# A change to a kernel

A Trainium2 kernel in raw Bass. Each change is traced through the code before it is run; then its result is given, and at the end why.

## The reference

~~~python
import numpy as np
import jax
import jax.numpy as jnp
def _softmax(x, axis=-1):
    return jax.nn.softmax(x, axis=axis)
def _gelu(x):
    return jax.nn.gelu(x, approximate=True)
def _silu(x):
    return jax.nn.silu(x)
def _sigmoid(x):
    return jax.nn.sigmoid(x)
def _layernorm(x, axis=-1, eps=1e-05):
    m = jnp.mean(x, axis=axis, keepdims=True)
    v = jnp.var(x, axis=axis, keepdims=True)
    return (x - m) / jnp.sqrt(v + eps)
def _scatter_add(tgt, idx, src, axis=0):
    return tgt.at[idx].add(src)
def _segment_sum(src, seg, n):
    return jax.ops.segment_sum(src, seg, n)
kernel_name = 'mk_adj_preln_d1_adj_r2_42ec4a'
def setup_inputs(seed: int=0):
    np.random.seed(seed)
    _w = jnp.asarray
    def _rec_inputs():
        import jax
        import jax.numpy as jnp
        _gk = jax.random.key(seed)
        x = -0.001003 + 1 * jax.random.normal(jax.random.fold_in(_gk, 1), (6144, 128), jnp.float32)
        _a = jax.random.bernoulli(jax.random.fold_in(_gk, 2), 0.000651042, (6144, 6144))
        adj = _a.astype(jnp.int32)
        return (x, adj)
    x, adj = _rec_inputs()
    def _L0_gnn_setup():
        import jax, jax.numpy as jnp
        import numpy as np
        M = 6144
        N = 6144
        D = 128
        TEMPERATURE = 0.07
        NEG_PAD = jnp.float32(-2 ** 32 + 1)
        key = jax.random.key(seed)
        k1, k2, k3, k4 = jax.random.split(key, 4)
        xx_anchor = jax.random.normal(k1, (M, D), dtype=jnp.float32)
        inp = jax.random.normal(k2, (N, D), dtype=jnp.float32)
        adj = (jax.random.uniform(k3, (M, N)) < 0.002).astype(jnp.int32)
        limit = jnp.sqrt(6.0 / (D + D)).astype(jnp.float32)
        weight = jax.random.uniform(k4, (D, D), minval=-limit, maxval=limit, dtype=jnp.float32)
        return {'xx_anchor': xx_anchor, 'input': inp, 'adj': adj, 'weight': weight}
    _L0_gnn_all = _L0_gnn_setup()
    _L0_gnn_in = {k: v for k, v in _L0_gnn_all.items() if k in ('input', 'weight')}
    del _L0_gnn_all
    return {'x': x, 'adj': adj, 'L0_gnn_input': _L0_gnn_in['input'], 'L0_gnn_weight': _L0_gnn_in['weight']}
def reference(x, adj, L0_gnn_input, L0_gnn_weight):
    import jax
    import jax.numpy as jnp
    def _L0_gnn_ref(xx_anchor, input, adj, weight):
        import jax, jax.numpy as jnp
        import numpy as np
        M = 6144
        N = 6144
        D = 128
        TEMPERATURE = 0.07
        NEG_PAD = jnp.float32(-2 ** 32 + 1)
        anchor_adj = jnp.einsum('md,de,ne->mn', xx_anchor, weight, input)
        scores = jnp.where(adj > 0, anchor_adj, NEG_PAD)
        atten = jax.nn.softmax(scores / TEMPERATURE, axis=1)
        return atten @ input
    h = jnp.maximum(_layernorm(x, axis=-1), 0.0)
    x = x + _L0_gnn_ref(h, L0_gnn_input, adj, L0_gnn_weight)
    return x
_drawn_inputs = setup_inputs
def setup_inputs(seed=0):
    import zlib
    import numpy as np
    out = dict(_drawn_inputs(seed))
    spreads = {}
    factors = {}
    for name, (base, spread) in spreads.items():
        noise = np.random.default_rng([zlib.crc32(name.encode()), seed]).standard_normal(out[name].shape)
        drawn = base * np.exp(spread * noise) if base else spread * noise
        out[name] = jnp.asarray(drawn.astype(out[name].dtype))
    for name, factor in factors.items():
        out[name] = (out[name] * factor).astype(out[name].dtype)
    return out
~~~

## The kernel

This version passes the check below. Parts that the changes do not touch are left out, as marked.

~~~python
import concourse.bass as bass
from concourse import mybir
from contextlib import ExitStack
def gnn_masked_attention_kernel(
    nc: bass.Bass,
    x: bass.AP,
    adj: bass.AP,
    nodes: bass.AP,
    weight: bass.AP,
    out: bass.AP,
):
    fp32 = mybir.dt.float32
    bf16 = mybir.dt.bfloat16
    fp16 = mybir.dt.float16
    int32 = mybir.dt.int32
    ALU = mybir.AluOpType
    ACT = mybir.ActivationFunctionType
    AX = mybir.AxisListType
    M, D = x.shape
    N = nodes.shape[0]
    P = 128
    TILES = M // P
    BLOCKS = N // P
    TURN = 512
    TURNS = N // TURN
    PER_TURN = TURN // P
    SCORE = 1024
    SCORES = N // SCORE
    CONV = 2048
    CONVS = N // CONV
    PER_CONV = CONV // SCORE
    PER_EXP = SCORE // TURN
    NODE_PARTS = N // 1024
    NODE_PART = BLOCKS // NODE_PARTS
    PARTS = 4
    PART = BLOCKS // PARTS
    PART_TURNS = TURNS // PARTS
    EXPONENT = 0xFF << 23
    NODES_TOP = 14
    LEAST_FIELD = 16
    EPS = 1e-5
    H_SCALE = 2.0 ** 12
    Y_TOP = 14
    LEAST_Y_FIELD = 101
    ABSENT = 2.0 ** 64
    TEMPERATURE = 0.07
    LOWEST = -3.0e38
    BANKS = 3
    CYCLES = 3
    CYCLE = 4
    P_TURN = {0: 0, 1: 1, 4: 2, 5: 3, 8: 4, 9: 5}
    MULTIPLIED = (2, 3, 6, 7, 10, 11)
    S_AT = {2: (1, 4), 3: (1, 5), 6: (2, 0), 7: (2, 1), 10: (2, 2), 11: (2, 3)}
    P_AT = ((0, 3), (0, 5), (1, 1))
    D_AT = ((0, 4), (1, 0), (1, 2))
    D_HALVES = 6
    P_TURNS = 6
    SUMS = 9
    EARLY = 4
    HEAD = 3
    TAIL = 5
    LAST = TILES - 1
    adj_v = adj.rearrange("(t p) n -> t p n", p=P)
    x_v = x.rearrange("(t p) d -> t p d", p=P)
    out_v = out.rearrange("(t p) d -> t p d", p=P)
    nodes_v = nodes.rearrange("(j g p b) d -> j p g (b d)", g=1024 // TURN, p=P, b=PER_TURN)
    ctx = ExitStack()
    with ctx:
        def sb(name, shape, dt):
            return ctx.enter_context(nc.sbuf_tensor(name, shape, dt))
        def pb(name, shape, dt):
            return ctx.enter_context(nc.psum_tensor(name, shape, dt))
        def sem(name):
            return ctx.enter_context(nc.semaphore(name))
        yT_hi = sb("yT_hi", [P, N], fp16)
        yT_lo = sb("yT_lo", [P, N], fp16)
        v = sb("v", [P, BLOCKS, 2, D], fp16)
        nodes_raw = sb("nodes_raw", [P, BLOCKS, D], fp32)
        probs = sb("probs", [P, 2, N], fp32)
        adj_i = sb("adj_i", [P, CONVS, CONV], int32)
        absent = sb("absent", [P, CONVS, CONV], bf16)
        present = sb("present", [P, 2, CONV], bf16)
# ... lines 83 to 91 left out
        fin_a = sb("fin_a", [P, 2, D], fp32)
        fin = sb("fin", [P, 2, D], fp32)
        ident = sb("ident", [P, P], fp32)
        w = sb("w", [P, D], fp32)
        wT = sb("wT", [P, D], fp32)
        minus_half = sb("minus_half", [P, 1], fp32)
        stats = sb("stats", [P, 2, 6], fp32)
        mean_var = sb("mean_var", [P, 2, 2], fp32)
        var_eps = sb("var_eps", [P, 2, 1], fp32)
        rstd = sb("rstd", [P, 2, 1], fp32)
        chunk_max = sb("chunk_max", [P, 2, SCORES], fp32)
        row_max = sb("row_max", [P, 2, 1], fp32)
        neg_max = sb("neg_max", [P, 2, 1], fp32)
# ... lines 105 to 115 left out
        scale = scale_bits[:, :].bitcast(fp32)
        unscale = unscale_bits[:, :].bitcast(fp32)
        w_sum = sb("w_sum", [P, 1], fp32)
        w_top = sb("w_top", [P, 1], fp32)
# ... lines 120 to 124 left out
        y_scale = y_scale_bits[:, :].bitcast(fp32)
# ... lines 126 to 128 left out
        spread_nodes = sb("spread_nodes", [P, P], fp32)
        nodesT = probs[:, 1, :]
        ps_s = [pb(f"ps_s{i}", [P, SCORE], fp32) for i in range(2)]
        ps_t = [pb(f"ps_t{i}", [P, TURN], fp32) for i in range(BANKS)]
        ps_o = pb("ps_o", [P, 512], fp32)
        nodes_bank = [ps_s[i][:, TURN:2 * TURN] for i in range(2)]
        y_bank = ps_t + [ps_o]
        Y_BANKS = BANKS + 1
        top_areas = [ps_t[0][:, 0:P], ps_o[:, 0:P]]
        w_in = sem("w_in")
        nodes_in = [sem(f"nodes_in{i}") for i in range(NODE_PARTS)]
        x_ln_in = [sem(f"x_ln_in{i}") for i in range(2)]
        x_res_in = [sem(f"x_res_in{i}") for i in range(2)]
        adj_in = [sem(f"adj_in{i}") for i in range(CONVS)]
        stored = [sem(f"stored{i}") for i in range(2)]
        ident_zero = sem("ident_zero")
        ident_done = sem("ident_done")
        half_done = sem("half_done")
        present_done = sem("present_done")
        absent_done = sem("absent_done")
        stats_done = sem("stats_done")
        aggr_done = sem("aggr_done")
        var_done = sem("var_done")
        rstd_done = sem("rstd_done")
        h_done = sem("h_done")
        h_turned = sem("h_turned")
        hT_hi_done = sem("hT_hi_done")
        hT_lo_done = sem("hT_lo_done")
        turned = sem("turned")
        w_turned = sem("w_turned")
        wT_done = sem("wT_done")
        nodes_turned = sem("nodes_turned")
        nodesT_done = sem("nodesT_done")
# ... lines 162 to 165 left out
        w_spread = sem("w_spread")
        w_sums_turned = sem("w_sums_turned")
        w_top_done = sem("w_top_done")
        nodes_spread = sem("nodes_spread")
        nodes_tops_turned = sem("nodes_tops_turned")
        y_bound_done = sem("y_bound_done")
        y_steps = sem("y_steps")
        scale_steps = sem("scale_steps")
        turn_freed = sem("turn_freed")
        y_made = sem("y_made")
        y_hi_done = sem("y_hi_done")
        y_lo_done = sem("y_lo_done")
        v_hi_done = sem("v_hi_done")
        v_lo_done = sem("v_lo_done")
        v_scaled = sem("v_scaled")
        v_last_done = sem("v_last_done")
        scores_made = sem("scores_made")
        masked = sem("masked")
        max_done = sem("max_done")
        neg_max_done = sem("neg_max_done")
        exp_done = sem("exp_done")
        exp_d_done = sem("exp_d_done")
# ... lines 188 to 199 left out
        def loads(u, s):
            return u * 8 + (16 - 8 * s)
        def evac(t, n, at=None):
            if at == LAST and n >= 8:
                n -= 2
            return t * TURNS + (n + 1 + EARLY)
        def high(t, n, at=None):
            return t * TURNS + (n - CYCLE + 3 + EARLY) if at == LAST and n >= 0 else evac(t, n)
        def has(at, ahead):
            return at is None or at + ahead < TILES
        def steps(eng, step):
            for t in range(HEAD):
                step(t, t % 2, t)
            with eng.Fori(HEAD, TILES - TAIL, 2) as i:
                step(i, 1, None)
                step(i + 1, 0, None)
            for t in range(TILES - TAIL, TILES):
                step(t, t % 2, t)
        block = ctx.enter_context(nc.Block())
        @block.sync
        def _(sp):
            def load_x(u, s):
                sp.dma_start(x_ln[:, s, :], x_v[u]).then_inc(x_ln_in[s], 16)
            def load_adj(u, c):
                sp.dma_start(adj_i[:, c, :], adj_v[u][:, c * CONV:(c + 1) * CONV]).then_inc(adj_in[c], 16)
            sp.dma_start(w[:, :], weight).then_inc(w_in, 16)
            for i in range(NODE_PARTS):
                blocks = slice(i * NODE_PART, (i + 1) * NODE_PART)
                sp.dma_start(nodes_raw[:, blocks, :].rearrange("p (g b) d -> p g (b d)", b=PER_TURN), nodes_v[i])\
                    .then_inc(nodes_in[i], 16)
            for c in range(CONVS):
                load_adj(0, c)
            sp.dma_start(x_res[:, 0, :], x_v[0]).then_inc(x_res_in[0], 16)
            for u in range(2, 4):
                sp.wait_ge(h_done, u - 1)
                load_x(u, u % 2)
            def early_adj(n):
                sp.wait_ge(present_done, n + 1)
                load_adj(n // CONVS + 1, n % CONVS)
            for n in range(2 * CONVS - 1):
                early_adj(n)
            def turn_d(u, c, g, count):
                d = c + g
                sp.wait_ge(turn_freed, count)
                sp.sem_inc(sp_waited, 1)
                if not (isinstance(u, int) and u == 0):
                    sp.wait_ge(pv_done, u * TURNS + (2 * c + g + 1 - TURNS))
                sp.sem_inc(sp_waited, 1)
                sp.dma_start_transpose(pT_dma[:, d, :, :], split[:, d % BANKS, :, :].rearrange("p s n -> p (s n)"))\
                    .then_inc(turned_in[d], 16)
            for g in range(2):
                turn_d(0, 0, g, g + 1)
            early_adj(2 * CONVS - 1)
            def step(t, par, at):
                def next_adj(c):
                    if has(at, 3):
                        sp.wait_ge(present_done, t * CONVS + (2 * CONVS + c + 1))
                        load_adj(t + 3, c)
                for g in range(2):
                    turn_d(t, 2, g, evac(t, g - 2))
                next_adj(0)
                for g in range(2):
                    turn_d(t, 4, g, evac(t, 2 + g))
                next_adj(1)
                if has(at, 4):
                    sp.wait_ge(h_done, t + 3)
                    load_x(t + 4, par)
                if has(at, 1):
                    for g in range(2):
                        turn_d(t + 1, 0, g, evac(t, 6 + g))
                next_adj(2)
                if has(at, 1):
                    if at != 0:
                        sp.wait_ge(fin_done, t)
                    s = 1 - par
                    sp.dma_start(x_res[:, s, :], x_v[t + 1]).then_inc(x_res_in[s], 16)
            steps(sp, step)
        @block.gpsimd
        def _(pool):
            nc.gpsimd.memset(ident[:, :], 0.0).then_inc(ident_zero, 1)
            nc.gpsimd.memset(minus_half[:, :], -0.5).then_inc(half_done, 1)
            pool.wait_ge(ident_zero, 1)
            nc.gpsimd.affine_select(out=ident[:, :], in_=ident[:, :], compare_op=ALU.not_equal, fill=1.0,
                                    base=0, pattern=[[-1, P]], channel_multiplier=1).then_inc(ident_done, 1)
            pool.wait_ge(half_done, 1)
            def make_h(u, s, free):
                pool.wait_ge(aggr_done, u + 1)
                pool.sem_inc(pool_waited, 1)
                nc.gpsimd.tensor_scalar(var_eps[:, s, :], mean_var[:, s, 1:2], EPS, H_SCALE ** -2, ALU.add, ALU.mult)\
                    .then_inc(var_done, 1)
                pool.wait_ge(var_done, u + 1)
                nc.gpsimd.tensor_tensor(rstd[:, s, :], var_eps[:, s, :], minus_half[:, :], ALU.pow)\
                    .then_inc(rstd_done, 1)
                pool.wait_ge(rstd_done, u + 1)
                if free:
                    pool.wait_ge(h_turned, u - 1)
                pool.sem_inc(pool_waited, 1)
                nc.gpsimd.tensor_scalar(h[:, s, :], x_ln[:, s, :], mean_var[:, s, 0:1], rstd[:, s, :],
                                        ALU.subtract, ALU.mult).then_inc(h_done, 1)
            def convert(u, s, c, free):
                flags = present[:, (s + c) % 2, :]
                pool.wait_ge(adj_in[c], u * 16 + 16)
                if not (isinstance(u, int) and u == 0 and c < 2):
                    pool.wait_ge(absent_done, u * CONVS + (c - 1))
                pool.sem_inc(pool_waited, 1)
                nc.gpsimd.tensor_scalar(flags, adj_i[:, c, :], 1.0, 0.0, ALU.min, ALU.max).then_inc(present_done, 1)
                pool.wait_ge(present_done, u * CONVS + c + 1)
                if free:
                    pool.wait_ge(masked, u * SCORES + (PER_CONV * (c + 1) - SCORES))
                pool.sem_inc(pool_waited, 1)
                nc.gpsimd.tensor_scalar(absent[:, c, :].rearrange("q (g b p) -> q g b p", b=PER_TURN, p=P),
                                        flags.rearrange("q (g p b) -> q g b p", b=PER_TURN, p=P),
                                        -ABSENT, ABSENT, ALU.mult, ALU.add).then_inc(absent_done, 1)
            make_h(0, 0, False)
            make_h(1, 1, False)
            for c in range(CONVS):
                convert(0, 0, c, False)
            make_h(2, 0, True)
            for c in range(CONVS):
                convert(1, 1, c, True)
            convert(2, 0, 0, True)
            blocks = slice((PARTS - 1) * PART, PARTS * PART)
            pool.wait_ge(scale_steps, 4)
            pool.wait_ge(v_hi_done, PARTS)
            nc.gpsimd.tensor_scalar(nodes_raw[:, blocks, :], nodes_raw[:, blocks, :], scale, 1.0, ALU.mult, ALU.mult)\
                .then_inc(v_scaled, 1)
            pool.wait_ge(v_scaled, 1)
            nc.gpsimd.tensor_tensor(v[:, blocks, 1, :], nodes_raw[:, blocks, :], v[:, blocks, 0, :], ALU.subtract)\
                .then_inc(v_last_done, 1)
            def step(t, par, at):
                if has(at, 2):
                    convert(t + 2, par, 1, True)
                    convert(t + 2, par, 2, True)
                if has(at, 3):
                    make_h(t + 3, 1 - par, True)
                    convert(t + 3, 1 - par, 0, True)
            steps(pool, step)
        @block.scalar
        def _(act):
            def hi_h(u, s):
                act.wait_ge(h_turned, u + 1)
                if not (isinstance(u, int) and u < 2):
                    act.wait_ge(scores_made, u * SCORES - SCORES)
                nc.scalar.activation(hT_hi[:, s, :], ps_s[s if isinstance(u, int) and u < 2 else 0][:, 0:P],
                                     ACT.Relu).then_inc(hT_hi_done, 1)
            def exp_p(u, s, c):
                act.wait_ge(neg_max_done, u + 1)
                part = probs[:, s, c * SCORE:(c + 1) * SCORE]
                nc.scalar.activation(part, part, ACT.Exp, bias=neg_max[:, s, :], scale=exp_scale[:, :],
                                     accum_out=chunk_sum[:, s, c // 2:c // 2 + 1]).then_inc(exp_done, 1)
            def exp_d(u, s, c, g, n, free):
                d = c + g
                col = (2 * c + g) * TURN
                act.wait_ge(neg_max_done, u + 1)
                if free is not None:
                    act.wait_ge(turn_freed, free)
                nc.scalar.activation(ps_t[n % BANKS][:, :], probs[:, s, col:col + TURN], ACT.Exp,
                                     bias=neg_max[:, s, :], scale=exp_scale[:, :],
                                     accum_out=chunk_sum[:, s, 3 + d:4 + d]).then_inc(exp_d_done, 1)
            def hi_d(u, c, g, n):
                d = c + g
                act.wait_ge(exp_d_done, u * D_HALVES + (d + 1))
                if d >= BANKS:
                    act.wait_ge(turned_in[d - BANKS], u * 16 + 16)
                elif not (isinstance(u, int) and u == 0):
                    act.wait_ge(turned_in[d + BANKS], u * 16)
                nc.scalar.activation(split[:, d % BANKS, 0, :], ps_t[n % BANKS][:, :], ACT.Copy)\
                    .then_inc(hi_done, 1)
            def v_hi(i):
                if i == 0:
                    act.wait_ge(scale_steps, 4)
                blocks = slice(i * PART, (i + 1) * PART)
                nc.scalar.activation(v[:, blocks, 0, :], nodes_raw[:, blocks, :], ACT.Copy, scale=scale)\
                    .then_inc(v_hi_done, 1)
            def hi_p(t, k, at):
                if at == LAST:
                    return
                p = P_TURN[k]
                act.wait_ge(turned, t * P_TURNS + (p + 1))
                if p >= BANKS:
                    act.wait_ge(pv_done, t * TURNS + (MULTIPLIED[p - BANKS] + 1))
                elif at != 0:
                    act.wait_ge(pv_done, t * TURNS + (MULTIPLIED[p + BANKS] + 1 - TURNS))
                nc.scalar.activation(pT_hi[:, p % BANKS, :], ps_t[k % BANKS][:, :], ACT.Copy).then_inc(hi_done, 1)
            for u in range(2):
                act.dma_start(x_ln[:, u, :], x_v[u]).then_inc(x_ln_in[u], 16)
            for k in range(TURNS):
                act.wait_ge(nodes_turned, k + 1)
                nc.scalar.activation(nodesT[:, k * TURN:(k + 1) * TURN], nodes_bank[k % 2], ACT.Copy)\
                    .then_inc(nodesT_done, 1)
                if k == 7:
                    for u in range(2):
                        hi_h(u, u)
            act.wait_ge(y_steps, 3)
            for k in range(TURNS):
                act.wait_ge(y_made, k + 1)
                nc.scalar.activation(yT_hi[:, k * TURN:(k + 1) * TURN], y_bank[k % Y_BANKS][:, :], ACT.Copy,
                                     scale=y_scale).then_inc(y_hi_done, 1)
                if k >= 5 and k % 2 == 1:
                    v_hi((k - 5) // 2)
            for g in range(2):
                exp_d(0, 0, 0, g, g - 4, None)
            for g in range(2):
                hi_d(0, 0, g, g - 4)
            exp_p(0, 0, 1)
            for g in range(2):
                exp_d(0, 0, 2, g, g - 2, 1 if g else None)
            for g in range(2):
                hi_d(0, 2, g, g - 2)
            def step(t, par, at):
                nxt = 1 - par
                for z in range(CYCLES):
                    hi_p(t, CYCLE * z, at)
                    ahead, c = P_AT[z]
                    if has(at, ahead):
                        exp_p(t + ahead, (par + ahead) % 2, c)
                    hi_p(t, CYCLE * z + 1, at)
                    if z == 0 and at != 0:
                        act.wait_ge(fin_done, t)
                        act.dma_start(out_v[t - 1], fin[:, nxt, :]).then_inc(stored[nxt], 16)
                    ahead, c = D_AT[z]
                    if has(at, ahead):
                        s = (par + ahead) % 2
                        for g in range(2):
                            n = CYCLE * z + 2 + g
                            exp_d(t + ahead, s, c, g, n, evac(t, n - BANKS))
                        if z == 0 and has(at, 2):
                            hi_h(t + 2, par)
                        for g in range(2):
                            hi_d(t + ahead, c, g, CYCLE * z + 2 + g)
                    elif z == 0 and has(at, 2):
                        hi_h(t + 2, par)
            steps(act, step)
            act.wait_ge(fin_done, TILES)
            last = (TILES - 1) % 2
            act.dma_start(out_v[TILES - 1], fin[:, last, :]).then_inc(stored[last], 16)
            for s in range(2):
                act.wait_ge(stored[s], 16 * (TILES // 2))
        @block.vector
        def _(dve):
            def x_stats(u, s):
                dve.wait_ge(x_ln_in[s], loads(u, s))
                nc.vector.bn_stats(stats[:, s, :], x_ln[:, s, :]).then_inc(stats_done, 1)
                dve.wait_ge(stats_done, u + 1)
                dve.sem_inc(dve_waited, 1)
                nc.vector.bn_aggr(mean_var[:, s, :], stats[:, s, :]).then_inc(aggr_done, 1)
            def lo_h(u, s, area):
                dve.wait_ge(hT_hi_done, u + 1)
                nc.vector.scalar_tensor_tensor(out=hT_lo[:, s, :], in0=area[:, 0:P], scalar=0.0,
                                               in1=hT_hi[:, s, :], op0=ALU.max, op1=ALU.subtract)\
                    .then_inc(hT_lo_done, 1)
            def mask(u, s, j):
                dve.wait_ge(absent_done, u * CONVS + (j // PER_CONV + 1))
                dve.wait_ge(scores_made, u * SCORES + (j + 1))
                dve.sem_inc(dve_waited, 1)
                c, part = j // PER_CONV, j % PER_CONV
                nc.vector.tensor_tensor_reduce(
                    out=probs[:, s, j * SCORE:(j + 1) * SCORE],
                    in0=ps_s[j % 2][:, :], in1=absent[:, c, part * SCORE:(part + 1) * SCORE],
                    scale=1.0, scalar=LOWEST, op0=ALU.subtract, op1=ALU.max,
                    accum_out=chunk_max[:, s, j:j + 1]).then_inc(masked, 1)
            def find_max(u, s):
                dve.wait_ge(masked, u * SCORES + SCORES)
                nc.vector.tensor_reduce(row_max[:, s, :], chunk_max[:, s, :], AX.X, ALU.max).then_inc(max_done, 1)
                dve.wait_ge(max_done, u + 1)
                nc.vector.tensor_scalar(neg_max[:, s, :], row_max[:, s, :], exp_scale[:, :], -1.0, ALU.mult, ALU.mult)\
                    .then_inc(neg_max_done, 1)
            def lo_p(t, k, at):
                n, p = k, P_TURN[k]
                if at == LAST:
                    dve.wait_ge(turned, t * P_TURNS + (p + 1))
                    dve.wait_ge(pv_done, t * TURNS + (MULTIPLIED[p - BANKS] + 1 - (0 if p >= BANKS else TURNS)))
                    nc.vector.tensor_copy(pT_hi[:, p % BANKS, :], ps_t[n % BANKS][:, :]).then_inc(last_hi_done, 1)
                    dve.wait_ge(last_hi_done, p + 1)
                else:
                    dve.wait_ge(hi_done, evac(t, n, at))
                nc.vector.tensor_tensor(pT_lo[:, p % BANKS, :], ps_t[n % BANKS][:, :], pT_hi[:, p % BANKS, :],
                                        ALU.subtract).then_inc(turn_freed, 1)
            def lo_d(c, g, n, count):
                d = c + g
                dve.wait_ge(hi_done, count)
                nc.vector.tensor_tensor(split[:, d % BANKS, 1, :], ps_t[n % BANKS][:, :], split[:, d % BANKS, 0, :],
                                        ALU.subtract).then_inc(turn_freed, 1)
            def invert_sum(u, s):
                dve.wait_ge(exp_done, u * 3 + 3)
                dve.wait_ge(exp_d_done, u * D_HALVES + D_HALVES)
                nc.vector.reduce_sum(row_sum[:, s, :], chunk_sum[:, s, :], AX.X).then_inc(sum_done, 1)
                dve.wait_ge(sum_done, u + 1)
                nc.vector.reciprocal(recip[:, s, :], row_sum[:, s, :]).then_inc(recip_done, 1)
                dve.wait_ge(recip_done, u + 1)
                nc.vector.tensor_scalar(inv_sum[:, s, :], recip[:, s, :], unscale, None, ALU.mult)\
                    .then_inc(inv_done, 1)
            def finish(u, s, free):
                dve.wait_ge(inv_done, u + 1)
                dve.wait_ge(x_res_in[s], loads(u, s))
                dve.wait_ge(pv_done, u * TURNS + TURNS)
                nc.vector.scalar_tensor_tensor(out=fin_a[:, s, :], in0=ps_o[:, 0:D], scalar=inv_sum[:, s, :],
                                               in1=x_res[:, s, :], op0=ALU.mult, op1=ALU.add)\
                    .then_inc(fin_a_done, 1)
                dve.wait_ge(fin_a_done, u + 1)
                if free:
                    dve.wait_ge(stored[s], loads(u - 2, s))
                nc.vector.scalar_tensor_tensor(out=fin[:, s, :], in0=ps_o[:, D:2 * D], scalar=inv_sum[:, s, :],
                                               in1=fin_a[:, s, :], op0=ALU.mult, op1=ALU.add)\
                    .then_inc(fin_done, 1)
            def y_lo(k):
                dve.wait_ge(y_hi_done, k + 1)
                cols = slice(k * TURN, (k + 1) * TURN)
                nc.vector.scalar_tensor_tensor(out=yT_lo[:, cols], in0=y_bank[k % Y_BANKS][:, :], scalar=y_scale,
                                               in1=yT_hi[:, cols], op0=ALU.mult, op1=ALU.subtract)\
                    .then_inc(y_lo_done, 1)
            def v_lo(i):
                dve.wait_ge(v_hi_done, i + 1)
                dve.wait_ge(scale_steps, 4)
                blocks = slice(i * PART, (i + 1) * PART)
                nc.vector.scalar_tensor_tensor(out=v[:, blocks, 1, :], in0=nodes_raw[:, blocks, :], scalar=scale,
                                               in1=v[:, blocks, 0, :], op0=ALU.mult, op1=ALU.subtract)\
                    .then_inc(v_lo_done, 1)
            def y_scales():
                dve.wait_ge(w_top_done, 1)
                dve.wait_ge(nodes_top_done, 1)
                nc.vector.tensor_tensor(y_bound[:, :], nodes_top[:, :], w_top[:, :], ALU.mult)\
                    .then_inc(y_bound_done, 1)
                dve.wait_ge(y_bound_done, 1)
                nc.vector.tensor_scalar(y_field[:, :], y_bound[:, :].bitcast(int32), EXPONENT, None,
                                        ALU.bitwise_and).then_inc(y_steps, 1)
                dve.wait_ge(y_steps, 1)
                nc.vector.tensor_scalar(y_down[:, :], y_field[:, :], float(LEAST_Y_FIELD << 23),
                                        float((2 * 127 + Y_TOP) << 23), ALU.max, ALU.subtract).then_inc(y_steps, 1)
                dve.wait_ge(y_steps, 2)
                nc.vector.tensor_scalar(y_scale_bits[:, :], y_down[:, :], -1.0, None, ALU.mult).then_inc(y_steps, 1)
                nc.vector.tensor_scalar(y_unscale_bits[:, :], y_field[:, :], float(LEAST_Y_FIELD << 23),
                                        float(Y_TOP << 23), ALU.max, ALU.subtract).then_inc(y_steps, 1)
                dve.wait_ge(y_steps, 4)
                nc.vector.tensor_scalar(exp_scale[:, :], y_unscale, 1.0 / (H_SCALE * TEMPERATURE), None, ALU.mult)\
                    .then_inc(y_steps, 1)
            def nodes_scale():
                nc.vector.tensor_scalar(field[:, :], nodes_top[:, :].bitcast(int32), EXPONENT, None,
                                        ALU.bitwise_and).then_inc(scale_steps, 1)
                dve.wait_ge(scale_steps, 1)
                nc.vector.tensor_scalar(down[:, :], field[:, :], float(LEAST_FIELD << 23),
                                        float((2 * 127 + NODES_TOP) << 23), ALU.max, ALU.subtract)\
                    .then_inc(scale_steps, 1)
                nc.vector.tensor_scalar(unscale_bits[:, :], field[:, :], float(LEAST_FIELD << 23),
                                        float(NODES_TOP << 23), ALU.max, ALU.subtract).then_inc(scale_steps, 1)
                dve.wait_ge(scale_steps, 3)
                nc.vector.tensor_scalar(scale_bits[:, :], down[:, :], -1.0, None, ALU.mult)\
                    .then_inc(scale_steps, 1)
            def find_part_max(i):
                dve.wait_ge(nodes_in[i], 16)
                nc.vector.tensor_reduce(part_max[:, i:i + 1], nodes_raw[:, i * NODE_PART:(i + 1) * NODE_PART, :], AX.XY,
                                        ALU.max, apply_absolute_value=True).then_inc(part_max_done, 1)
            dve.wait_ge(w_in, 16)
            nc.vector.tensor_reduce(w_sum[:, :], w[:, :], AX.X, ALU.add, apply_absolute_value=True)\
# ... lines 554 to 556 left out
            nc.vector.tensor_scalar(spread_w[:, :], ident[:, :], 0.0, w_sum[:, :], ALU.mult, ALU.add)\
                .then_inc(w_spread, 1)
            dve.wait_ge(w_turned, 1)
            nc.vector.tensor_copy(wT[:, :], ps_o[:, 0:D]).then_inc(wT_done, 1)
            x_stats(0, 0)
            x_stats(1, 1)
            dve.wait_ge(w_sums_turned, 1)
            nc.vector.tensor_reduce(w_top[:, :], top_areas[0], AX.X, ALU.max).then_inc(w_top_done, 1)
            for i in range(NODE_PARTS):
                find_part_max(i)
            dve.wait_ge(part_max_done, NODE_PARTS)
            nc.vector.reduce_max(nodes_max[:, :], part_max[:, :], AX.X).then_inc(nodes_max_done, 1)
            dve.wait_ge(nodes_max_done, 1)
            nc.vector.tensor_scalar(spread_nodes[:, :], ident[:, :], 0.0, nodes_max[:, :], ALU.mult, ALU.add)\
                .then_inc(nodes_spread, 1)
            for u in range(2):
                lo_h(u, u, ps_s[u])
            dve.wait_ge(nodes_tops_turned, 1)
            nc.vector.tensor_reduce(nodes_top[:, :], top_areas[1], AX.X, ALU.max).then_inc(nodes_top_done, 1)
            y_scales()
            for k in range(TURNS):
                y_lo(k)
                if k == 1:
                    nodes_scale()
                if k == 7:
                    x_stats(2, 0)
                if k >= 5 and k % 2 == 1:
# ... lines 584 to 586 left out
            find_max(0, 0)
            for j in range(2):
                mask(1, 1, j)
            for g in range(2):
                lo_d(0, g, g - 4, g + 1)
            mask(1, 1, 2)
            v_lo(0)
            mask(1, 1, 3)
            def step(t, par, at):
                nxt = 1 - par
                if at != 0:
                    finish(t - 1, nxt, at is None or at > 2)
                for z in range(CYCLES):
                    ahead, c = ((0, 2), (0, 4), (1, 0))[z]
                    if has(at, ahead):
                        for g in range(2):
                            n = CYCLE * z - 2 + g
                            lo_d(c, g, n, high(t, n, at))
                    lo_p(t, CYCLE * z, at)
                    for q in range(2):
                        ahead, j = S_AT[CYCLE * z + 2 + q]
                        if has(at, ahead):
                            mask(t + ahead, (par + ahead) % 2, j)
                            if j == SCORES - 1:
                                if has(at, 2):
                                    lo_h(t + 2, par, ps_s[0])
                                find_max(t + ahead, (par + ahead) % 2)
                        if q == 0:
                            lo_p(t, CYCLE * z + 1, at)
                            if z == 1 and has(at, 3):
                                x_stats(t + 3, nxt)
                            if z == 2:
                                invert_sum(t, par)
                            if at == 0 and z < 2:
                                v_lo(1 + z)
            steps(dve, step)
            finish(TILES - 1, (TILES - 1) % 2, True)
        @block.tensor
        def _(pe):
            def turn_h(u, s, area):
                pe.wait_ge(h_done, u + 1)
                nc.tensor.transpose(area[:, 0:P], h[:, s, :], ident[:, :]).then_inc(h_turned, 1)
            def score(s, j, i):
                part, y, q = ((hT_hi, yT_hi, 0), (hT_hi, yT_lo, 0), (hT_hi, yT_hi, 1), (hT_hi, yT_lo, 1),
# ... lines 631 to 636 left out
            def scores_ready(u, j):
                if not (isinstance(u, int) and u == 0 and j < 2):
                    pe.wait_ge(masked, u * SCORES + (j - 1))
            def turn(t, par, k, at):
                if k % 2 == 0:
                    pe.wait_ge(exp_done, t * 3 + (P_TURN[k] // 2 + 1))
                pe.wait_ge(turn_freed, evac(t, 5 if at == TILES - 1 and k == 9 else k - BANKS))
                for b in range(PER_TURN):
                    col = (k + 2) * TURN + b * P
                    made = nc.tensor.transpose(ps_t[k % BANKS][:, b * P:(b + 1) * P], probs[:, par, col:col + P],
                                               ident[:, :])
                made.then_inc(turned, 1)
            def product(t, par, k, at):
                if at == 0 and k % PART_TURNS == 0:
                    if k // PART_TURNS == PARTS - 1:
                        pe.wait_ge(v_last_done, 1)
                    else:
                        pe.wait_ge(v_lo_done, k // PART_TURNS + 1)
                if k in MULTIPLIED:
                    p = MULTIPLIED.index(k)
                    pe.wait_ge(turn_freed, evac(t, k - 2, at))
                    hi = [pT_hi[:, p % BANKS, b * P:(b + 1) * P] for b in range(PER_TURN)]
                    lo = [pT_lo[:, p % BANKS, b * P:(b + 1) * P] for b in range(PER_TURN)]
                else:
                    d = k // CYCLE * 2 + k % 2
                    pe.wait_ge(turned_in[d], t * 16 + 16)
                    hi = [pT_dma[:, d, b, :] for b in range(PER_TURN)]
                    lo = [pT_dma[:, d, PER_TURN + b, :] for b in range(PER_TURN)]
                area = ps_o
                for b in range(PER_TURN):
                    blk = k * PER_TURN + b
                    nc.tensor.matmul(area[:, 0:2 * D], hi[b], v[:, blk, :, :].rearrange("p s d -> p (s d)"),
                                     start=(blk == 0), stop=(blk == BLOCKS - 1), skip_group_check=True)
                    made = nc.tensor.matmul(area[:, 0:D], lo[b], v[:, blk, 0, :],
                                            start=False, stop=(blk == BLOCKS - 1), skip_group_check=True)
                made.then_inc(pv_done, 1)
            pe.wait_ge(ident_done, 1)
            pe.wait_ge(w_in, 16)
            nc.tensor.transpose(ps_o[:, 0:D], w[:, :], ident[:, :]).then_inc(w_turned, 1)
            pe.wait_ge(w_spread, 1)
            nc.tensor.transpose(top_areas[0], spread_w[:, :], ident[:, :]).then_inc(w_sums_turned, 1)
            def make_y(k):
                pe.wait_ge(nodesT_done, k + 1)
                if k == 0:
                    pe.wait_ge(wT_done, 1)
                    pe.wait_ge(w_top_done, 1)
                if k >= Y_BANKS:
                    pe.wait_ge(y_lo_done, k - Y_BANKS + 1)
                nc.tensor.matmul(y_bank[k % Y_BANKS][:, :], wT[:, :], nodesT[:, k * TURN:(k + 1) * TURN],
                                 start=True, stop=True).then_inc(y_made, 1)
            for k in range(TURNS):
                if k % 2 == 0:
                    pe.wait_ge(nodes_in[k // 2], 16)
                if k >= 2:
                    pe.wait_ge(nodesT_done, k - 1)
                for b in range(PER_TURN):
                    made = nc.tensor.transpose(nodes_bank[k % 2][:, b * P:(b + 1) * P],
                                               nodes_raw[:, k * PER_TURN + b, :], ident[:, :])
                made.then_inc(nodes_turned, 1)
                if k == 7:
                    for u in range(2):
                        turn_h(u, u, ps_s[u])
                if k in (3, 7):
                    make_y(k // 4)
            pe.wait_ge(nodes_spread, 1)
            nc.tensor.transpose(top_areas[1], spread_nodes[:, :], ident[:, :]).then_inc(nodes_tops_turned, 1)
            make_y(2)
            pe.wait_ge(nodes_top_done, 1)
            make_y(3)
            pe.wait_ge(hT_lo_done, 2)
            pe.wait_ge(nodesT_done, TURNS)
            def first_scores(j):
                pe.wait_ge(y_lo_done, 2 * (j + 1))
                scores_ready(0, j)
                for i in range(6):
                    score(0, j, i)
            for k in range(Y_BANKS, TURNS):
                make_y(k)
                if k % 2 == 1:
# ... lines 716 to 722 left out
            def scores(t, par, k, at):
                ahead, j = S_AT[k]
                if has(at, ahead):
                    scores_ready(t + ahead, j)
                    if j == 0:
                        pe.wait_ge(hT_lo_done, t + 3)
                    for i in range(6):
                        score((par + ahead) % 2, j, i)
            def step(t, par, at):
                for z in range(CYCLES):
                    k = CYCLE * z
                    turn(t, par, k, at)
                    scores(t, par, k + 2, at)
                    turn(t, par, k + 1, at)
                    if z == 0 and at != 0:
                        pe.wait_ge(fin_done, t)
                    for q in range(2):
                        product(t, par, k + q, at)
                    scores(t, par, k + 3, at)
                    if z == 0 and has(at, 2):
                        pe.wait_ge(masked, t * SCORES + (SCORES + 5))
                        turn_h(t + 2, par, ps_s[0])
                    for q in range(2, CYCLE):
                        product(t, par, k + q, at)
            steps(pe, step)
_INS = ["x", "adj", "L0_gnn_input", "L0_gnn_weight"]
def kernel(**inputs):
# ... lines 750 to 755 left out
    for name in _INS:
        a = _np.ascontiguousarray(inputs[name])
        arrays[f"in_{name}_dram"] = a
        args.append(nc.dram_tensor(f"in_{name}_dram", a.shape, _mybir.dt.from_np(a.dtype), kind="ExternalInput").ap())
    shape = inputs["x"].shape
    args.append(nc.dram_tensor("out_0_dram", shape, _mybir.dt.float32, kind="ExternalOutput").ap())
# ... lines 762 to 765 left out
~~~

## The check

Each version is built for the chip and then run in the instruction-level simulator with its race detector on. The run must end, and the outputs must be finite and agree with the reference within bounds. A version can fail by a data race, a semaphore race, a deadlock, NaN or inf, wrong values, a read of memory that it has not written, or a refusal by the build. The simulator fills memory that was never written with NaN and refuses most reads of bytes that still belong to an earlier tile.

## Change 1, to the kernel above

~~~diff
--- before.py
+++ after.py
@@ -57,6 +57,8 @@
     P_TURNS = 6
     SUMS = 9
     EARLY = 4
+    V_POOL = (0, 3)
+    V_VECTOR = (1, 2)
     HEAD = 3
     TAIL = 5
     LAST = TILES - 1
@@ -95,6 +97,7 @@
         w = sb("w", [P, D], fp32)
         wT = sb("wT", [P, D], fp32)
         minus_half = sb("minus_half", [P, 1], fp32)
+        absent_top = sb("absent_top", [P, 1], fp32)
         stats = sb("stats", [P, 2, 6], fp32)
         mean_var = sb("mean_var", [P, 2, 2], fp32)
         var_eps = sb("var_eps", [P, 2, 1], fp32)
@@ -134,7 +137,7 @@
         nodes_bank = [ps_s[i][:, TURN:2 * TURN] for i in range(2)]
         y_bank = ps_t + [ps_o]
         Y_BANKS = BANKS + 1
-        top_areas = [ps_t[0][:, 0:P], ps_o[:, 0:P]]
+        top_areas = [ps_o[:, 2 * P:3 * P], ps_o[:, 0:P]]
         w_in = sem("w_in")
         nodes_in = [sem(f"nodes_in{i}") for i in range(NODE_PARTS)]
         x_ln_in = [sem(f"x_ln_in{i}") for i in range(2)]
@@ -144,8 +147,10 @@
         ident_zero = sem("ident_zero")
         ident_done = sem("ident_done")
         half_done = sem("half_done")
+        top_set = sem("top_set")
         present_done = sem("present_done")
         absent_done = sem("absent_done")
+        absent_early_done = sem("absent_early_done")
         stats_done = sem("stats_done")
         aggr_done = sem("aggr_done")
         var_done = sem("var_done")
@@ -178,7 +183,7 @@
         v_hi_done = sem("v_hi_done")
         v_lo_done = sem("v_lo_done")
         v_scaled = sem("v_scaled")
-        v_last_done = sem("v_last_done")
+        v_lo_pool_done = sem("v_lo_pool_done")
         scores_made = sem("scores_made")
         masked = sem("masked")
         max_done = sem("max_done")
@@ -205,6 +210,10 @@
             return t * TURNS + (n + 1 + EARLY)
         def high(t, n, at=None):
             return t * TURNS + (n - CYCLE + 3 + EARLY) if at == LAST and n >= 0 else evac(t, n)
+        def by_block(part):
+            return part.rearrange("q (g b p) -> q g b p", b=PER_TURN, p=P)
+        def by_row(part):
+            return part.rearrange("q (g p b) -> q g b p", b=PER_TURN, p=P)
         def has(at, ahead):
             return at is None or at + ahead < TILES
         def steps(eng, step):
@@ -278,6 +287,7 @@
         def _(pool):
             nc.gpsimd.memset(ident[:, :], 0.0).then_inc(ident_zero, 1)
             nc.gpsimd.memset(minus_half[:, :], -0.5).then_inc(half_done, 1)
+            nc.gpsimd.memset(absent_top[:, :], ABSENT).then_inc(top_set, 1)
             pool.wait_ge(ident_zero, 1)
             nc.gpsimd.affine_select(out=ident[:, :], in_=ident[:, :], compare_op=ALU.not_equal, fill=1.0,
                                     base=0, pattern=[[-1, P]], channel_multiplier=1).then_inc(ident_done, 1)
@@ -296,36 +306,54 @@
                 pool.sem_inc(pool_waited, 1)
                 nc.gpsimd.tensor_scalar(h[:, s, :], x_ln[:, s, :], mean_var[:, s, 0:1], rstd[:, s, :],
                                         ALU.subtract, ALU.mult).then_inc(h_done, 1)
-            def convert(u, s, c, free):
-                flags = present[:, (s + c) % 2, :]
+            def flags(s, c):
+                return present[:, (s + c) % 2, :]
+            def find_present(u, s, c):
                 pool.wait_ge(adj_in[c], u * 16 + 16)
-                if not (isinstance(u, int) and u == 0 and c < 2):
-                    pool.wait_ge(absent_done, u * CONVS + (c - 1))
+                if not (isinstance(u, int) and u < 2):
+                    pool.wait_ge(absent_done, u * CONVS + (c - 2))
                 pool.sem_inc(pool_waited, 1)
-                nc.gpsimd.tensor_scalar(flags, adj_i[:, c, :], 1.0, 0.0, ALU.min, ALU.max).then_inc(present_done, 1)
+                nc.gpsimd.tensor_scalar(flags(s, c), adj_i[:, c, :], 1.0, 0.0, ALU.min, ALU.max)\
+                    .then_inc(present_done, 1)
+            def make_absent(u, s, c, free):
                 pool.wait_ge(present_done, u * CONVS + c + 1)
                 if free:
                     pool.wait_ge(masked, u * SCORES + (PER_CONV * (c + 1) - SCORES))
                 pool.sem_inc(pool_waited, 1)
-                nc.gpsimd.tensor_scalar(absent[:, c, :].rearrange("q (g b p) -> q g b p", b=PER_TURN, p=P),
-                                        flags.rearrange("q (g p b) -> q g b p", b=PER_TURN, p=P),
-                                        -ABSENT, ABSENT, ALU.mult, ALU.add).then_inc(absent_done, 1)
+                nc.gpsimd.tensor_scalar(by_block(absent[:, c, :]), by_row(flags(s, c)), -ABSENT, ABSENT,
+                                        ALU.mult, ALU.add).then_inc(absent_done, 1)
+            def convert(u, s, c, free):
+                find_present(u, s, c)
+                make_absent(u, s, c, free)
+            def v_lo_pool(n):
+                i = V_POOL[n]
+                blocks = slice(i * PART, (i + 1) * PART)
+                pool.wait_ge(scale_steps, 4)
+                pool.wait_ge(v_hi_done, i + 1)
+                nc.gpsimd.tensor_scalar(nodes_raw[:, blocks, :], nodes_raw[:, blocks, :], scale, 1.0,
+                                        ALU.mult, ALU.mult).then_inc(v_scaled, 1)
+                pool.wait_ge(v_scaled, n + 1)
+                nc.gpsimd.tensor_tensor(v[:, blocks, 1, :], nodes_raw[:, blocks, :], v[:, blocks, 0, :], ALU.subtract)\
+                    .then_inc(v_lo_pool_done, 1)
             make_h(0, 0, False)
             make_h(1, 1, False)
             for c in range(CONVS):
+                if c == 2:
+                    pool.wait_ge(absent_done, 1)
                 convert(0, 0, c, False)
+            pool.wait_ge(absent_done, 2)
+            find_present(1, 1, 0)
+            pool.wait_ge(absent_done, 3)
+            find_present(1, 1, 1)
+            make_absent(1, 1, 0, True)
             make_h(2, 0, True)
-            for c in range(CONVS):
-                convert(1, 1, c, True)
+            v_lo_pool(0)
+            pool.wait_ge(absent_done, 4)
+            find_present(1, 1, 2)
+            make_absent(1, 1, 2, True)
+            pool.wait_ge(absent_early_done, 1)
             convert(2, 0, 0, True)
-            blocks = slice((PARTS - 1) * PART, PARTS * PART)
-            pool.wait_ge(scale_steps, 4)
-            pool.wait_ge(v_hi_done, PARTS)
-            nc.gpsimd.tensor_scalar(nodes_raw[:, blocks, :], nodes_raw[:, blocks, :], scale, 1.0, ALU.mult, ALU.mult)\
-                .then_inc(v_scaled, 1)
-            pool.wait_ge(v_scaled, 1)
-            nc.gpsimd.tensor_tensor(v[:, blocks, 1, :], nodes_raw[:, blocks, :], v[:, blocks, 0, :], ALU.subtract)\
-                .then_inc(v_last_done, 1)
+            v_lo_pool(1)
             def step(t, par, at):
                 if has(at, 2):
                     convert(t + 2, par, 1, True)
@@ -381,6 +409,11 @@
                 elif at != 0:
                     act.wait_ge(pv_done, t * TURNS + (MULTIPLIED[p + BANKS] + 1 - TURNS))
                 nc.scalar.activation(pT_hi[:, p % BANKS, :], ps_t[k % BANKS][:, :], ACT.Copy).then_inc(hi_done, 1)
+            def y_hi(k):
+                act.wait_ge(y_steps, 3)
+                act.wait_ge(y_made, k + 1)
+                nc.scalar.activation(yT_hi[:, k * TURN:(k + 1) * TURN], y_bank[k % Y_BANKS][:, :], ACT.Copy,
+                                     scale=y_scale).then_inc(y_hi_done, 1)
             for u in range(2):
                 act.dma_start(x_ln[:, u, :], x_v[u]).then_inc(x_ln_in[u], 16)
             for k in range(TURNS):
@@ -390,13 +423,18 @@
                 if k == 7:
                     for u in range(2):
                         hi_h(u, u)
-            act.wait_ge(y_steps, 3)
+                if k == TURNS - 2:
+                    y_hi(0)
             for k in range(TURNS):
-                act.wait_ge(y_made, k + 1)
-                nc.scalar.activation(yT_hi[:, k * TURN:(k + 1) * TURN], y_bank[k % Y_BANKS][:, :], ACT.Copy,
-                                     scale=y_scale).then_inc(y_hi_done, 1)
+                if k > 0:
+                    y_hi(k)
                 if k >= 5 and k % 2 == 1:
                     v_hi((k - 5) // 2)
+            act.wait_ge(top_set, 1)
+            act.wait_ge(present_done, CONVS + 2)
+            act.wait_ge(masked, 2 * PER_CONV)
+            nc.scalar.activation(by_block(absent[:, 1, :]), by_row(present[:, 0, :]), ACT.Identity,
+                                 bias=absent_top[:, :], scale=-ABSENT).then_inc(absent_early_done, 1)
             for g in range(2):
                 exp_d(0, 0, 0, g, g - 4, None)
             for g in range(2):
@@ -449,7 +487,12 @@
                                                in1=hT_hi[:, s, :], op0=ALU.max, op1=ALU.subtract)\
                     .then_inc(hT_lo_done, 1)
             def mask(u, s, j):
-                dve.wait_ge(absent_done, u * CONVS + (j // PER_CONV + 1))
+                if isinstance(u, int) and u == 1 and j // PER_CONV == 1:
+                    dve.wait_ge(absent_early_done, 1)
+                elif isinstance(u, int) and (u == 0 or u == 1 and j < PER_CONV):
+                    dve.wait_ge(absent_done, u * CONVS + (j // PER_CONV + 1))
+                else:
+                    dve.wait_ge(absent_done, u * CONVS + j // PER_CONV)
                 dve.wait_ge(scores_made, u * SCORES + (j + 1))
                 dve.sem_inc(dve_waited, 1)
                 c, part = j // PER_CONV, j % PER_CONV
@@ -560,8 +603,6 @@
             nc.vector.tensor_copy(wT[:, :], ps_o[:, 0:D]).then_inc(wT_done, 1)
             x_stats(0, 0)
             x_stats(1, 1)
-            dve.wait_ge(w_sums_turned, 1)
-            nc.vector.tensor_reduce(w_top[:, :], top_areas[0], AX.X, ALU.max).then_inc(w_top_done, 1)
             for i in range(NODE_PARTS):
                 find_part_max(i)
             dve.wait_ge(part_max_done, NODE_PARTS)
@@ -569,11 +610,13 @@
             dve.wait_ge(nodes_max_done, 1)
             nc.vector.tensor_scalar(spread_nodes[:, :], ident[:, :], 0.0, nodes_max[:, :], ALU.mult, ALU.add)\
                 .then_inc(nodes_spread, 1)
-            for u in range(2):
-                lo_h(u, u, ps_s[u])
+            dve.wait_ge(w_sums_turned, 1)
+            nc.vector.tensor_reduce(w_top[:, :], top_areas[0], AX.X, ALU.max).then_inc(w_top_done, 1)
             dve.wait_ge(nodes_tops_turned, 1)
             nc.vector.tensor_reduce(nodes_top[:, :], top_areas[1], AX.X, ALU.max).then_inc(nodes_top_done, 1)
             y_scales()
+            for u in range(2):
+                lo_h(u, u, ps_s[u])
             for k in range(TURNS):
                 y_lo(k)
                 if k == 1:
@@ -590,7 +633,6 @@
             for g in range(2):
                 lo_d(0, g, g - 4, g + 1)
             mask(1, 1, 2)
-            v_lo(0)
             mask(1, 1, 3)
             def step(t, par, at):
                 nxt = 1 - par
@@ -618,7 +660,7 @@
                             if z == 2:
                                 invert_sum(t, par)
                             if at == 0 and z < 2:
-                                v_lo(1 + z)
+                                v_lo(V_VECTOR[z])
             steps(dve, step)
             finish(TILES - 1, (TILES - 1) % 2, True)
         @block.tensor
@@ -648,10 +690,11 @@
                 made.then_inc(turned, 1)
             def product(t, par, k, at):
                 if at == 0 and k % PART_TURNS == 0:
-                    if k // PART_TURNS == PARTS - 1:
-                        pe.wait_ge(v_last_done, 1)
+                    part = k // PART_TURNS
+                    if part in V_POOL:
+                        pe.wait_ge(v_lo_pool_done, V_POOL.index(part) + 1)
                     else:
-                        pe.wait_ge(v_lo_done, k // PART_TURNS + 1)
+                        pe.wait_ge(v_lo_done, V_VECTOR.index(part) + 1)
                 if k in MULTIPLIED:
                     p = MULTIPLIED.index(k)
                     pe.wait_ge(turn_freed, evac(t, k - 2, at))
@@ -679,7 +722,6 @@
                 pe.wait_ge(nodesT_done, k + 1)
                 if k == 0:
                     pe.wait_ge(wT_done, 1)
-                    pe.wait_ge(w_top_done, 1)
                 if k >= Y_BANKS:
                     pe.wait_ge(y_lo_done, k - Y_BANKS + 1)
                 nc.tensor.matmul(y_bank[k % Y_BANKS][:, :], wT[:, :], nodesT[:, k * TURN:(k + 1) * TURN],
@@ -698,14 +740,16 @@
                         turn_h(u, u, ps_s[u])
                 if k in (3, 7):
                     make_y(k // 4)
-            pe.wait_ge(nodes_spread, 1)
-            nc.tensor.transpose(top_areas[1], spread_nodes[:, :], ident[:, :]).then_inc(nodes_tops_turned, 1)
+                if k == TURNS - 3:
+                    pe.wait_ge(nodes_spread, 1)
+                    nc.tensor.transpose(top_areas[1], spread_nodes[:, :], ident[:, :]).then_inc(nodes_tops_turned, 1)
             make_y(2)
             pe.wait_ge(nodes_top_done, 1)
             make_y(3)
-            pe.wait_ge(hT_lo_done, 2)
-            pe.wait_ge(nodesT_done, TURNS)
             def first_scores(j):
+                if j == 0:
+                    pe.wait_ge(hT_lo_done, 2)
+                    pe.wait_ge(nodesT_done, TURNS)
                 pe.wait_ge(y_lo_done, 2 * (j + 1))
                 scores_ready(0, j)
                 for i in range(6):
~~~

### Trace

1. The diff, in order.
- Constants `V_POOL=(0,3)` and `V_VECTOR=(1,2)`; buffer `absent_top` [P,1].
- `top_areas[0]` moves from `ps_t[0]` to `ps_o[:, 2*P:3*P]`.
- Semaphores `top_set` and `absent_early_done` are new; `v_last_done` becomes `v_lo_pool_done`. `by_block` and `by_row` are view helpers.
- Pool: `convert` is split, its flag wait changes, the prologue is reordered, and two `v_lo_pool` calls appear.
- ACT: `y_hi(0)` moves after nodesT k=10; one Identity activation writes `absent[:,1]`.
- DVE: `mask` waits change; the `w_top` reduce moves behind `spread_nodes`; `lo_h` moves behind `y_scales`; `v_lo(0)` goes.
- PE: v waits change; the `w_top_done` wait goes; the nodes-top transpose moves to k=9; two waits move into `first_scores(0)`.

2. Do the `absent_done` counts still match? CONVS=3. Tile 0 gives 1,2,3; (1,c0) gives 4; (1,c2) gives 5; tile 2 gives 6,7,8. For u≥2, chunk c gives 3u+c. `mask` waits 3u+c there, 4 for tile 1 c0, 5 for c2 and `absent_early_done` for c1. Tile 3 chunk 0 waits 9, the ninth increment. The last tile, 47, waits 141..143 by the same formula. The counts agree.

3. Are the flag buffers reused too early? Chunk q=3u+c uses slot q%2. q=2 waits 1 (q=0); q=3 waits 2 (q=1); q=4 waits 3 (q=2); q=5 waits 4 (q=3). q=6 reuses ACT's slot and has `pool.wait_ge(absent_early_done, 1)`. q=7 waits `absent_done` 5, made by q=5; q=8 waits 6. Every slot has its reader finished.

4. ACT's early chunk: (1,c1) uses slot (1+1)%2=0 and `present_done` 5=CONVS+2, as read. `absent[:,1]` was read by masks 2 and 3 of tile 0, and `masked` ≥4 covers them. The next writer, (2,c1), waits `masked` ≥10, after masks that waited on ACT. `absent_top` is filled before `top_set`. Identity gives -ABSENT·flag+ABSENT, 0 or 2^64, both exact in bf16. Operands are SBUF, bias is [P,1], and the view has the same three free dims Pool used.

5. Could `present_done` 4 be met by the wrong increment? q=3 and q=4 may both be outstanding, both on Pool. The Trainium skill, "PSUM — Partial Sum Buffer", calls the GpSimd queue strict FIFO. Its GPSIMD page warns that cores are not a barrier between instructions, but an instruction completes only when all eight cores are done; each core takes q=3 before q=4, so 4 stands for q=3. The flags are read on the same partitions. SP's loads at `present_done` n+1 still go by q: its order is unchanged.

6. v pieces: pool part 0 waits `v_hi_done` 1, part 3 waits 4; `v_scaled` is waited at 1 and 2. PE k=0 waits `v_lo_pool_done` 1, k=9 waits 2; k=3 and k=6 wait `v_lo_done` 1 and 2, made by `v_lo(1)` and `v_lo(2)` in step 0. The `nodes_raw` overwrite follows `scale_steps` 4 (after DVE maxima) and `v_hi_done` (after ACT saw all `nodes_turned`). This closes.

7. Is there a cycle in the prologue? ACT at k=10 waits `y_steps` 3, which needs `nodes_tops_turned`; PE posts it after its k=9, needing `nodesT_done` 8 only. `nodes_spread` needs loads and DVE work that does not wait for `lo_h`. `y_made` 1 comes from PE k=3. `make_y(3)` needs `nodes_top_done`; `make_y(4)` needs `y_lo_done` 1, which follows `lo_h`, fed by `hT_hi_done` at ACT k=7. Pool's `v_lo_pool(0)` needs ACT k=5, and masks of tile 0 need only `absent_done` ≤3, posted before. ACT's early chunk needs `present_done` 5, reachable at `absent_done` 3. No cycle shows in the printed lines; DVE lines 584 to 586 and PE 716 to 722 are left out.

8. Moved `lo_h`: it reads the first banks of `ps_s`, while node transposes use the second banks. `first_scores(0)` waits `hT_lo_done` 2 before overwriting. The j=0 call itself is in left-out lines.

9. The area move: `ps_o` is [P,512] fp32, one 2 KiB bank, so columns 0:128 and 256:384 share it. DVE runs
`tensor_scalar(spread_w...).then_inc(w_spread, 1)`, `dve.wait_ge(w_turned, 1)`, `tensor_copy(wT[:, :], ps_o[:, 0:D])`.
PE runs the w transpose (`w_turned`), then `pe.wait_ge(w_spread, 1)` and `transpose(top_areas[0], ...)`, now into `ps_o[:, 256:384]`. Does anything order this write with the copy? `w_spread` is posted before the copy; `wT_done` is awaited only in `make_y(0)`, later on PE. Nothing orders them. When `w_spread` reaches 1 both engines become ready, so they would overlap in practice. Before the change the write was in `ps_t[0]`, another bank.

10. A second pair: DVE posts `nodes_spread` and then reduces `top_areas[0]`, columns 256:384. PE at k=9 waits, of DVE's semaphores, only `nodes_spread` and transposes into `ps_o[:, 0:128]`. The old order placed that reduce before `nodes_spread`. The moved reduce and this write are unordered in the same bank as well.

11. Are disjoint columns harmless? The bytes do not overlap, so values alone would survive in a byte model. The Trainium skill's PSUM page says a TensorE write and a VectorE read in one bank and quadrant collide even at disjoint columns, raising `PSUM_COLLISION`; all 128 partitions put them in the same quadrants. The remaining uses keep banks apart: `make_y(3)` waits `nodes_top_done`, after both reduces; `make_y(0)` on `ps_t[0]` no longer needs `w_top_done`, since the area left that bank.

12. Weighing: `absent_top` adds four bytes, and slots, counts and waits close. The open fault is the shared `ps_o` bank, met first between the `wT` copy and the spread-w transpose, then between the `w_top` reduce and the nodes-top transpose. No semaphore orders either pair. The doubt is whether the detector tests banks or bytes only. The forecast is a PSUM bank conflict reported as a data race in the prologue.

Verdict before the run: it fails with a data race (chance of passing: 30 in 100).

### Result

The version failed with a data race.

~~~text
PsumBankConflict: PSUM bank conflict (core 0): PE WRITE(ps_o) and the earlier DVE READ(ps_o) both use PSUM bank 7, partitions 0-31, and nothing orders them: the earlier instruction is DVE instruction #3 and engine PE is only synchronized with DVE instructions through #2.
Prior Instruction I-1807 : DVE TensorCopy wait:S[w_turned]>=1 out=[dt.float32@wT_set:[[128, 128], [1, 128]]] in=[dt.float32@ps_o_set:[[512, 128], [1, 128]]]  update:S[wT_done]++1
Current Instruction I-2785 :  PE Matmult wait:S[w_spread]>=1 out=[dt.float32@ps_o_set+256:[[512, 128], [1, 128]]] in=[dt.float32@ident_set:[[128, 128], [1, 128]], dt.float32@spread_w_set:[[128, 128], [1, 128]]] start_tensor_calc=True stop_tensor_calc=True is_transpose=True tile_size=(128, 128) tile_position=(0, 0)  update:S[w_sums_turned]++1
~~~

## Trying a fix

Step 9 found this: I-1807 is the `wT` copy on DVE, I-2785 the PE transpose into `ps_o_set+256`, bank 7. The repair holds PE for `wT_done`. Step 10's pair gets the same cure, a PE wait on `w_top_done` before `top_areas[1]` is written.

~~~diff
--- before.py
+++ after.py
@@ -718,4 +718,5 @@
             nc.tensor.transpose(ps_o[:, 0:D], w[:, :], ident[:, :]).then_inc(w_turned, 1)
             pe.wait_ge(w_spread, 1)
+            pe.wait_ge(wT_done, 1)
             nc.tensor.transpose(top_areas[0], spread_w[:, :], ident[:, :]).then_inc(w_sums_turned, 1)
             def make_y(k):
@@ -743,4 +744,5 @@
                 if k == TURNS - 3:
                     pe.wait_ge(nodes_spread, 1)
+                    pe.wait_ge(w_top_done, 1)
                     nc.tensor.transpose(top_areas[1], spread_nodes[:, :], ident[:, :]).then_inc(nodes_tops_turned, 1)
             make_y(2)
~~~

Each `ps_o` write now follows the DVE read it met. Neither wait can close a cycle: the copy needs only `w_turned`, and the `w_top` reduce needs `w_sums_turned`, both posted earlier on PE. `make_y(3)` already waits for `nodes_top_done`. Both semaphores are incremented once, so no count shifts. The remaining risk is a fault further on, in the reordered Pool prologue, the early ACT chunk or the lines left out. Chance of passing: 87 in 100.

The patched version passed the check.

The pass confirms the patched order raises no finding in the simulator; it was not run on a chip. Both waits cure by ordering: neither PE write to `ps_o` can now overlap the read that DVE made there. They give up the overlap of those transposes with the copy and the reduce. The `w_top_done` hunk was not tested alone; running the `w_top` reduce before `nodes_spread` is posted would order its pair too.

## Why change 1 failed

The deciding rule, from the Trainium skill's page "PSUM — Partial Sum Buffer", is per bank and quadrant: a TensorE write overlapping a VectorE read collides even at disjoint columns. Before the change no semaphore ordered these two instructions either; the separate bank of `ps_t[0]` protected them. A chip would be harmed whenever the two overlap, with `PSUM_COLLISION` and mostly wrong read data; no run shown here was on a chip.

The trace in hindsight. The forecast was right, for the right cause: step 9 decided it, and step 11 supplied the bank rule. The result settles step 12's doubt whether the detector tests banks or bytes.

Two waits in step 7 are understated. "needing `nodesT_done` 8 only": PE also passes `wT_done` 1 in `make_y(0)` and `h_done` 2 in `turn_h` before k=9. "masks of tile 0 need only `absent_done` ≤3": `mask` also waits `scores_made`, up to 6. Neither creates a cycle.

Step 10's second pair is a real fault by the same rule, though the failing run did not report it; the patched version orders it with the wait for `w_top_done`. Steps 7 and 8 leaned on left-out lines, and both said so.

To carry over. When a PSUM scratch area moves into a bank already in use, list every other engine's access to that bank in the quadrants the area covers, whichever columns it touches, and find what orders each pair; disjoint columns do not separate a TensorE write from a VectorE read.
